# A change to a kernel

A Trainium2 kernel in raw Bass. Each change is traced through the code before it is run; then its result is given, and at the end why.

## The inputs

From the reference program:

~~~python
kernel_name = 'mk_xattn_seq_d4_seqx_r8_5d1ffe'
~~~

The reference program's inputs, by name, type and shape:

~~~text
x: float32 [64, 64, 256]
ctx_2048: float32 [64, 64, 256]
mask_BxS2_bf1: bool [64, 64]
L0_xattn_Wn: float32 [64, 64]
L0_xattn_bn: float32 [64]
L0_xattn_Wm: float32 [64, 64]
L0_xattn_bm: float32 [64]
L0_xattn_Wl: float32 [64, 64]
L0_xattn_bl: float32 [64]
L0_xattn_Wo: float32 [64, 64]
L0_xattn_bo: float32 [64]
L1_xattn_Wq: float32 [256, 256]
L1_xattn_Wk: float32 [256, 256]
L1_xattn_Wv: float32 [256, 256]
L1_xattn_Wo: float32 [256, 256]
L1_xattn_ln_gamma: float32 [256]
L1_xattn_ln_beta: float32 [256]
L1_xattn_gate: float32 [1]
L2_xattn_Wq: float32 [256, 256]
L2_xattn_Wk: float32 [256, 256]
L2_xattn_Wv: float32 [256, 256]
L2_xattn_Wo: float32 [256, 256]
L2_xattn_ln_gamma: float32 [256]
L2_xattn_ln_beta: float32 [256]
L2_xattn_gate: float32 [1]
L3_xattn_w_q: float32 [256, 256]
L3_xattn_w_k: float32 [256, 256]
L3_xattn_w_v: float32 [256, 256]
L3_xattn_w_o: float32 [256, 256]
L3_xattn_alpha: float32 []
~~~

## The kernel

This version passes the check below. Parts that the changes do not touch are left out, as marked.

~~~python
from contextlib import ExitStack
import concourse.bass as bass
from concourse import mybir
F32 = mybir.dt.float32
F32R = mybir.dt.float32r
U8 = mybir.dt.uint8
ALU = mybir.AluOpType
ACT = mybir.ActivationFunctionType
AX_X = mybir.AxisListType.X
P = 128
B, C, D = 64, 64, 256
NH, HD = 16, 16
GB = 8
NG = B // GB
NP = GB // 2
TOK = GB * C
HALF = TOK // 2
NK = D // P
NJ = NH // 2
EPS = 1e-5
VW = HD * 2 + 1
V0W = C + 1
def group_order(front):
    def p(name, i):
        return [("P", name, i)]
    def at(kind, l, *i):
        return [(kind, l, n) for n in i]
    def S(l, i):
        return at("S", l, i)
    def X(l, i):
        return at("X", l, i)
    def T(l, i):
        return at("T", l, i)
    def A(l, i):
        return at("A", l, i)
    def nxt(step):
        return [step] if front else []
# ... lines 38 to 41 left out
    for b in range(2, GB):
        o += S(0, b) + X(0, b - 1) + A(0, b - 2) + T(0, b - 1)
        o += {3: p("K1", 1), 6: p("Q1", 0), 7: X(0, 7) + p("V1", 0)}.get(b, [])
        o += nxt(("ST", b // 2 - 1)) if b % 2 else []
    o += S(1, 0) + A(0, 6) + T(0, 7) + S(1, 1) + X(1, 0) + p("V1", 1) + A(0, 7) + nxt(("ST", 3)) + nxt(("MV", 0))
    o += S(1, 2) + X(1, 1) + p("K2", 0) + S(1, 3) + p("Q1", 1) + T(1, 0) + X(1, 2) + p("K2", 1)
    o += A(1, 0) + S(1, 4) + X(1, 3) + S(1, 5) + T(1, 1) + X(1, 4)
    o += S(1, 6) + A(1, 1) + X(1, 5) + S(1, 7) + T(1, 2) + X(1, 6) + p("V2", 0) + p("AT1", 0)
    o += A(1, 2) + X(1, 7) + p("O1", 0) + T(1, 3) + p("V2", 1) + p("Q2", 0)
    o += A(1, 3) + S(2, 0) + S(2, 1) + X(2, 0) + p("AT1", 1) + p("K3", 0)
    o += S(2, 2) + X(2, 1) + p("O1", 1) + S(2, 3) + T(2, 0) + X(2, 2) + p("K3", 1) + p("Q2", 1)
    o += A(2, 0) + S(2, 4) + X(2, 3) + S(2, 5) + T(2, 1) + X(2, 4)
    o += S(2, 6) + A(2, 1) + X(2, 5) + S(2, 7) + T(2, 2) + X(2, 6) + p("V3", 0) + p("AT2", 0)
    o += A(2, 2) + X(2, 7) + p("O2", 0) + T(2, 3) + p("V3", 1)
    o += A(2, 3) + S(3, 0) + p("AT2", 1) + f[0] + f[1] + p("O2", 1) + X(3, 0) + f[2] + f[3]
    o += S(3, 1) + T(3, 0) + p("XN", 0) + X(3, 1) + f[4] + f[5] + p("XN", 1) + T(3, 1) + p("PV", 0) + f[6] + f[7]
    return o + p("PV", 1) + f[8] + f[9] + f[10] + f[11]
def front_order():
    return [("P", n, i) for n in ("xT", "cT", "nT", "Mn", "Mm", "V0") for i in range(2)]
def prologue_order():
    def p(*names):
        return [("P", n, 0) for n in names]
    f = front_order()
    o = p("W0T") + f[0:2] + [("ST", n) for n in range(NP)] + [("MV", 0)] + p("MS") + f[2:4] + [("NM", 0), ("TG", 0)]
    o += p("Wq1", "Wk1", "Wv1") + f[4:8] + p("Wq2", "Wk2", "Wv2") + [("KB", 1)] + p("Wo3T", "M3", "Wo1", "VW3", "W0")
    o += [("KB", 2)] + p("VB1", "Wo2", "VB2")
    return o + f[8:]
def build(nc, x, ctx_in, mask, w, cst, out):
    ORDER = group_order(True)
    LAST_ORDER = group_order(False)
    PROLOGUE = prologue_order()
    FRONT = front_order()
    SPLIT_WEIGHTS = [s for s in PROLOGUE if s[0] == "P" and s not in FRONT and (s[1][0] == "W" and s[1][1] in "qkv" or s[1] in ("Wo1", "Wo2", "M3", "VW3"))]
    def numbered(order, kind):
        n, at = 0, {}
        for s in order:
            if kind == "A" and s[0] == "A" and s[1] == 0:
                at[s] = n
                n += s[2] % 2
            elif s[0] == kind:
                per = {"T": {1: 2, 2: 2}, "A": {1: 2, 2: 2}}.get(kind, {}).get(s[1], 1)
                at[s] = n
                n += per
        return at, n
    p_at, p_n = numbered(ORDER, "P")
    p_at_last, _ = numbered(LAST_ORDER, "P")
    p_at_pro, p_n_pro = numbered(PROLOGUE, "P")
    s_at, s_n = numbered(ORDER, "S")
    t_at, t_n = numbered(ORDER, "T")
    a_at, a_n = numbered(ORDER, "A")
    assert p_n % 2 == 0 and p_n_pro % 2 == 0 and s_n % 2 == 0 and t_n % 2 == 0 and a_n % 2 == 0
    P_BASE = p_n_pro // 2
    def p_count(g, step, last):
        if g is None:
            n = p_at_pro[step]
            return n % 2, n // 2 + 1
        n = (p_at_last if last else p_at)[step]
        return n % 2, g * (p_n // 2) + (P_BASE + n // 2 + 1)
    def ring_count(g, n, total):
        fills = g * (total // 2) + (n // 2 + 1)
        return n % 2, fills, g * (total // 2) + (n // 2 + 2)
    with ExitStack() as stack:
        def sb(name, shape, dt=F32):
            return stack.enter_context(nc.sbuf_tensor(name, shape, dt))
        def pair_of(name, shape):
            return sb(name + "_hi", shape, F32R), sb(name + "_lo", shape, F32R)
        def sem(name):
            return stack.enter_context(nc.semaphore(name))
        def bank(name):
            return stack.enter_context(nc.psum_tensor(name, [P, 512], F32))
        const = sb("const", [P, 2 * P + 6])
        ident = const[:, 0:P]
        block = const[:, P:2 * P]
        parity = const[:, 2 * P:2 * P + 2]
        own_slot = const[:, 2 * P + 2:2 * P + 6]
        w0_cols = sb("w0_cols", [P, 3])
        w0T = sb("w0T", [P, 3, P])
        wv0 = sb("wv0", [P, P])
        v0_bias = sb("v0_bias", [P, 2, C])
        work = sb("work", [P, 12, NK * D])
        raw = {n: work[:, i, :].rearrange("o (k h) -> o k h", k=NK)
               for i, n in enumerate(("q1", "k1", "v1", "o1", "q2", "k2", "v2", "o2", "q3", "k3", "v3", "o3"))}
        wT = {n: pair_of(f"wT_{n}", [P, NK, D]) for n in ("q1", "k1", "v1", "o1", "q2", "k2", "v2", "o2", "k3", "v3")}
# ... lines 125 to 132 left out
        mask_col = sb("mask_col", [P, B // 2])
# ... lines 134 to 161 left out
        beta_row = kbd[1][:, 0, 0:2].rearrange("p a b c -> p (a b c)").rearrange("p (l h) -> p l h", l=2)
        v2 = [sb(f"v2_{l}", [P, NP, NJ, 2, VW]) for l in (1, 2)]
        qe = work[:, 8:12, :].rearrange("p a b -> p (a b)").rearrange("p (k b q t) -> p k b q t", k=NK, b=GB, q=2)
        negmax = sb("negmax", [P, 2, NJ])
        shifted = sb("shifted", [P, 2, 512])
        wo3T = shifted[:, :, 0:D]
        probs = work[:, 0:4, :]
        probsT = work[:, 4:8, :]
        recip = sb("recip", [P, 2, 8])
        x_scaled = sb("x_scaled", [P, 2, 2, C])
        attn = xT[:].rearrange("t k n -> t (k n)").rearrange("t (p h j d) -> t p h j d", p=NP, h=2, j=NJ)
        attnT = pair_of("attnT", [P, 2, HALF])
        k3T = sb("k3T", [P, NK, TOK])
        v3 = sb("v3", [P, NP, D])
        sums3 = sb("sums3", [P, 2, 2])
        recip3 = sb("recip3", [P, 2, 2])
        probs3 = sb("probs3", [P, NP, 2, C])
        result = sb("result", [P, NP, D])
        v_bias_wide = result[:, 2:4, :].rearrange("p l (m c) -> p l m c", m=NK)
        bias_product = shifted[:, :, D:2 * D]
        bl_wide, bo_row = result[:, 0, 0:P], result[:, 1, 0:C]
        proj = [bank("proj0"), bank("proj1")]
        scores = [bank("scores0"), bank("scores1")]
        turned = [bank("turned0"), bank("turned1")]
        weighted = [bank("weighted0"), bank("weighted1")]
        proj_full, proj_free = [sem(f"proj_full{i}") for i in range(2)], [sem(f"proj_free{i}") for i in range(2)]
        scores_full, scores_free = [sem(f"scores_full{i}") for i in range(2)], [sem(f"scores_free{i}") for i in range(2)]
        turned_full, turned_free = [sem(f"turned_full{i}") for i in range(2)], [sem(f"turned_free{i}") for i in range(2)]
        weighted_full, weighted_free = [sem(f"weighted_full{i}") for i in range(2)], [sem(f"weighted_free{i}") for i in range(2)]
        b0_loaded = sem("b0_loaded")
        w0_loaded, w3_loaded, w1_loaded, w2_loaded = sem("w0_loaded"), sem("w3_loaded"), sem("w1_loaded"), sem("w2_loaded")
        const_loaded, mask_loaded, scales_loaded = sem("const_loaded"), sem("mask_loaded"), sem("scales_loaded")
        group_loaded = sem("group_loaded")
        cleared, w0_ready = sem("cleared"), sem("w0_ready")
        mask_ready, mix_col_ready, mask_sum_ready = sem("mask_ready"), sem("mix_col_ready"), sem("mask_sum_ready")
        tanh_ready, bl_ready = sem("tanh_ready"), sem("bl_ready")
        pool_held, sp_held, dve_held, act_held = sem("pool_held"), sem("sp_held"), sem("dve_held"), sem("act_held")
        sum_columns_ready = sem("sum_columns_ready")
        w_hi, o_sorted_ready = sem("w_hi"), sem("o_sorted_ready")
        stats_ready, mv_ready = sem("stats_ready"), sem("mv_ready")
        ve_ready, rstd_ready, normed = sem("ve_ready"), sem("rstd_ready"), sem("normed")
        mix_step, mix_ready = sem("mix_step"), sem("mix_ready")
        half_ready = sem("half_ready")
        ctx_hi, k_spread, kv_ready = sem("ctx_hi"), sem("k_spread"), sem("kv_ready")
        bias_step, o_bias_ready = sem("bias_step"), sem("o_bias_ready")
        rowmax, exps, recip_ready, state_sum, state_hi, state_split = sem("rowmax"), sem("exps"), sem("recip_ready"), sem("state_sum"), sem("state_hi"), sem("state_split")
        attn_hi, sums_ready, probs3_ready, stored = sem("attn_hi"), sem("sums_ready"), sem("probs3_ready"), sem("stored")
        result_free = sem("result_free")
        x_g = x.rearrange("(g p h) c d -> g (h c) p d", p=NP, h=2)
        c_g = ctx_in.rearrange("(g p h) c d -> g (h c) p d", p=NP, h=2)
        y_g = out.rearrange("(g q p h) c d -> g q (h c) p d", q=2, p=2, h=2)
        m_g = mask.rearrange("(g k) s -> g (k s)", k=GB)
        blk = stack.enter_context(nc.Block())
        def w_in(m):
            return m.rearrange("(k p) h -> p k h", p=P)
        @blk.sync
        def _(sp):
            def hold(signal, n):
                sp.wait_ge(signal, n)
                sp.sem_inc(sp_held, 1)
            def load_group(g):
                sp.dma_start(mrow_u8[:].rearrange("r p k -> r (p k)"),
                             m_g[g].unsqueeze(0).broadcast_to([P, TOK])).then_inc(group_loaded, 16)
                sp.dma_start(x_raw[:], x_g[g]).then_inc(group_loaded, 16)
                sp.dma_start(c_raw[:], c_g[g]).then_inc(group_loaded, 16)
            def iteration(g, last):
                if not last:
                    for i in range(2):
                        hold(proj_full[i], g * (p_n // 2) + P_BASE)
                    hold(normed, g + 1)
                    hold(mix_ready, g + 1)
                    load_group(g + 1)
                for q in range(2):
                    i, n = p_count(g, ("P", "PV", q), last)
                    hold(proj_free[i], n)
                    sp.dma_start(y_g[g, q], result[:, 2 * q:2 * q + 2, :]).then_inc(stored, 16)
                sp.wait_ge(stored, 32 * g + 32)
                sp.sem_inc(result_free, 1)
            sp.dma_start(const[:], cst).then_inc(const_loaded, 16)
            sp.dma_start(mask_u8[:], mask.rearrange("(p h) s -> p (h s)", h=2)).then_inc(mask_loaded, 16)
            load_group(0)
            for n in "qkvo":
                sp.dma_start(raw[n + "1"][:], w_in(w[f"L1_xattn_W{n}"])).then_inc(w1_loaded, 16)
            for l in (1, 2):
                for k in range(NK):
                    sp.dma_start(gamma[:, l - 1, k:k + 1], w[f"L{l}_xattn_ln_gamma"][P * k:P * k + P].unsqueeze(1)).then_inc(scales_loaded, 16)
                sp.dma_start(beta_row[:, l - 1, :], w[f"L{l}_xattn_ln_beta"].unsqueeze(0).broadcast_to([P, D])).then_inc(scales_loaded, 16)
                sp.dma_start(gates[:, l - 1:l], w[f"L{l}_xattn_gate"].unsqueeze(0).broadcast_to([P, 1])).then_inc(scales_loaded, 16)
            sp.dma_start(gates[:, 2:3], w["L3_xattn_alpha"].unsqueeze(0).broadcast_to([P, 1])).then_inc(scales_loaded, 16)
            for n in "qkvo":
                sp.dma_start(raw[n + "2"][:], w_in(w[f"L2_xattn_W{n}"])).then_inc(w2_loaded, 16)
            for i, n in enumerate(("bn", "bm", "bl")):
                sp.dma_start(w0_cols[:, i:i + 1], w[f"L0_xattn_{n}"].unsqueeze(1).unsqueeze(0).broadcast_to([2, C, 1])).then_inc(b0_loaded, 16)
            sp.dma_start(bo_row, w["L0_xattn_bo"].unsqueeze(0).broadcast_to([P, C])).then_inc(b0_loaded, 16)
            sp.sem_inc(result_free, 1)
            with sp.Fori(0, NG - 1) as g:
                iteration(g, False)
            iteration(NG - 1, True)
        @blk.tensor
        def _(pe):
            def split_product(o, lhs, rhs, first, last):
                (lh, ll), (rh, rl) = lhs, rhs
                pe.matmul(o, lh, rh, start=first, stop=False)
                pe.matmul(o, lh, rl, start=False, stop=False)
                return pe.matmul(o, ll, rh, start=False, stop=last)
            def cut(hl, *index):
                return hl[0][index], hl[1][index]
            ALL = slice(None)
            def features_by_tokens(o, wname, m, operand):
                for k in range(NK):
                    mm_ = split_product(o, cut(wT[wname], ALL, k, slice(P * m, P * m + P)), cut(operand, ALL, k, ALL),
                                        k == 0, k == NK - 1)
                return mm_
            def half_group(o, wname, operand):
                for m in range(NK):
                    mm_ = features_by_tokens(o[:, HALF * m:HALF * m + HALF], wname, m, operand)
                return mm_
            def tokens_by_features(o, operand, wname, p):
                for k in range(NK):
                    mm_ = split_product(o, cut(operand, ALL, k, slice(P * p, P * p + P)), cut(wT[wname], ALL, k, ALL),
                                        k == 0, k == NK - 1)
                return mm_
            def wait_copied(g, last, steps, filling=None):
                base = 0 if g is None else g * (p_n // 2)
                need = {}
                for step in steps:
                    bk, n = p_count(None if g is None else 0, step, last)
                    need[bk] = max(need.get(bk, 0), n)
                if filling:
                    bk, n = p_count(None if g is None else 0, filling, last)
                    need[bk] = max(need.get(bk, 0), n - 1)
                for bk, n in need.items():
                    if n:
                        pe.wait_ge(proj_free[bk], base + n)
            def proj_step(g, step, last):
                _, name, i = step
                bk, n = p_count(g, step, last)
                o = proj[bk]
                wait_copied(g, last, [("P", "AT" + name[1], i)] if name in ("O1", "O2") else [], filling=step)
                if name == "xT":
                    if i == 0 and g is None:
                        pe.wait_ge(group_loaded, 48)
                    elif i == 0:
                        pe.wait_ge(group_loaded, g * 48 + 96)
                    for p in range(NP):
                        mm_ = pe.transpose(o[:, P * p:P * p + P], x_raw[:, p, P * i:P * i + P], ident)
                elif name == "cT":
                    for p in range(NP):
                        mm_ = pe.transpose(o[:, P * p:P * p + P], c_raw[:, p, P * i:P * i + P], ident)
                elif name == "nT":
                    if i == 0:
                        pe.wait_ge(normed, 1 if g is None else g + 2)
                        pe.wait_ge(mix_ready, 1 if g is None else g + 2)
                    for p in range(NP):
                        mm_ = pe.matmul(o[:, P * p:P * p + P], c_norm[:, p, P * i:P * i + P], mix[:, p, :],
                                        start=True, stop=True)
                elif name in ("Mn", "Mm"):
                    src, wi = (x_norm, 0) if name == "Mn" else (c_norm, 1)
                    for q in range(2):
                        mm_ = pe.matmul(o[:, D * q:D * q + D], w0T[:, wi, :], src[:, 2 * i + q, :], start=True, stop=True)
                elif name == "V0":
                    for q in range(2):
                        for s in range(2):
# ... lines 325 to 337 left out
                elif name in ("AT1", "AT2"):
                    for q in range(2):
                        p = 2 * i + q
                        for c in range(2):
                            ba, _, na = ring_count(g, a_at[("A", int(name[2]), p)] + c, a_n)
                            pe.wait_ge(weighted_free[ba], na)
                        for h in range(2):
                            mm_ = pe.transpose(o[:, (2 * q + h) * P:(2 * q + h + 1) * P],
                                               attn[:, p, h].rearrange("t j d -> t (j d)"), ident)
                elif name in ("O1", "O2"):
                    mm_ = half_group(o, f"o{name[1]}", attnT)
                elif name == "XN":
                    for q in range(2):
                        p = 2 * i + q
                        for k in range(NK):
                            mm_ = pe.transpose(o[:, D * q + P * k:D * q + P * k + P], state[:, k, P * p:P * p + P], ident)
                elif name == "PV":
                    bt, _, nt = ring_count(g, t_at[("T", 3, i)], t_n)
                    pe.wait_ge(turned_free[bt], nt)
                    for q in range(2):
                        p = 2 * i + q
                        mm_ = pe.matmul(o[:, D * q:D * q + D], probsT[:, i, P * q:P * q + P], v3[:, p, :], start=True, stop=True)
                mm_.then_inc(proj_full[bk], 1)
            def weight_step(step):
                name = step[1]
                bk, n = p_count(None, step, False)
                o = proj[bk]
                wait_copied(None, False, {"W0": [("P", "W0T", 0)], "VW3": [("P", "Wo3T", 0)]}.get(name, []), filling=step)
                if name == "W0T":
                    pe.wait_ge(const_loaded, 16)
                    pe.wait_ge(w0_ready, 2)
                    pe.wait_ge(mask_ready, 1)
                    for i in range(3):
                        pe.transpose(o[:, P * i:P * i + P], w0_bd[:, i, :], ident)
                    mm_ = pe.transpose(o[:, 3 * P:3 * P + B // 2], mask_f[:], ident[0:B // 2, 0:B // 2])
                elif name == "W0":
                    pe.wait_ge(bl_ready, 1)
                    pe.matmul(o[:, 0:P], bl_wide, w0T[:, 2, :], start=True, stop=True)
                    mm_ = pe.matmul(o[:, P:2 * P], w0_bd[:, 3, :], w0T[:, 2, :], start=True, stop=True)
                elif name == "MS":
                    mm_ = pe.matmul(o[:, 0:B // 2], block, mask_col[:], start=True, stop=True)
                elif name == "Wo3T":
                    pe.wait_ge(w3_loaded, 64)
                    for k in range(NK):
                        for m in range(NK):
                            mm_ = pe.transpose(o[:, D * k + P * m:D * k + P * m + P], raw["o3"][:, m, P * k:P * k + P], ident)
                elif name == "M3":
                    for k in range(NK):
                        for m in range(NK):
                            mm_ = pe.matmul(o[:, D * k:D * k + D], raw["k3"][:, m, P * k:P * k + P], raw["q3"][:, m, :],
                                            start=m == 0, stop=m == NK - 1)
                elif name == "VW3":
                    for k in range(NK):
                        for m in range(NK):
                            mm_ = pe.matmul(o[:, D * k:D * k + D], raw["v3"][:, m, P * k:P * k + P], wo3T[:, m, :],
                                            start=m == 0, stop=m == NK - 1)
                elif name in ("VB1", "VB2"):
                    l = int(name[2])
                    pe.wait_ge(bias_step, 2 * l)
                    for m in range(NK):
                        mm_ = pe.transpose(o[:, P * m:P * m + P], v_bias_wide[:, l - 1, m, :], ident)
                else:
                    which, l = name[1], name[2]
                    if which == "q":
                        pe.wait_ge(w1_loaded if l == "1" else w2_loaded, 64)
                    src = raw[which + l] if which != "o" else o_sorted[int(l) - 1]
                    if which == "o":
                        pe.wait_ge(o_sorted_ready, int(l))
                    for k in range(NK):
                        for m in range(NK):
                            mm_ = pe.transpose(o[:, D * k + P * m:D * k + P * m + P], src[:, m, P * k:P * k + P], ident)
                mm_.then_inc(proj_full[bk], 1)
            def scores_step(g, step, last):
                _, l, i = step
                bk, n, _ = ring_count(g, s_at[step], s_n)
                o = scores[bk]
                pe.wait_ge(scores_free[bk], n)
                if l == 0:
                    if i == 0:
                        for r in range(2):
                            pe.wait_ge(proj_free[r], g * (p_n // 2) + (P_BASE - 1))
                    h = C * (i % 2)
                    for u in range(2):
# ... lines 421 to 430 left out
                else:
                    wait_copied(g, last, [("P", "O2", i), ("P", "K3", 0), ("P", "K3", 1)])
                    for q in range(2):
                        p = 2 * i + q
# ... lines 435 to 438 left out
            def turn_step(g, step):
                _, l, i = step
                for c in range(2 if l in (1, 2) else 1):
                    bk, n, _ = ring_count(g, t_at[step] + c, t_n)
                    o = turned[bk]
                    pe.wait_ge(turned_free[bk], n)
                    if l == 0:
                        ba, _, na = ring_count(g, s_at[("S", 0, i)], s_n)
                        pe.wait_ge(scores_free[ba], na)
                        for s in range(2):
# ... lines 449 to 462 left out
            def weighted_step(g, step, last):
                _, l, i = step
                for c in range(2 if l in (1, 2) else 1):
                    n0 = a_at[step] + c
                    bk, n, _ = ring_count(g, n0, a_n)
                    o = weighted[bk]
                    if l or i % 2 == 0:
                        pe.wait_ge(weighted_free[bk], n)
                    bt, _, nt = ring_count(g, t_at[("T", l, i)] + c, t_n)
                    pe.wait_ge(turned_free[bt], nt)
                    if l == 0:
                        if i == 0:
                            for r in range(2):
                                pe.wait_ge(proj_free[r], g * (p_n // 2) + P_BASE)
                        for u in range(2):
                            for s in range(2):
# ... lines 479 to 481 left out
                    else:
                        if l == 1 and i == 0 and c == 0:
                            pe.wait_ge(sum_columns_ready, g + 1)
                        if i % 2 == 0 and c == 0:
                            wait_copied(g, last, [("P", f"V{l}", i // 2)])
                        e = probsT[:, 2 * (i % 2) + c, :].rearrange("k (j t) -> k j t", t=P)
                        for j in range(4):
                            mm_ = pe.matmul(o[:, 2 * VW * j:2 * VW * (j + 1)], e[:, j, :],
                                            v2[l - 1][:, i, 4 * c + j].rearrange("k b v -> k (b v)"), start=True, stop=True)
                    if l or i % 2:
                        mm_.then_inc(weighted_full[bk], 1)
            def iteration(g, last):
                for step in (LAST_ORDER if last else ORDER):
                    if step[0] == "P":
                        proj_step(g, step, last)
                    elif step[0] == "S":
                        scores_step(g, step, last)
                    elif step[0] == "T":
                        turn_step(g, step)
                    elif step[0] == "A":
                        weighted_step(g, step, last)
            for free in scores_free + turned_free + weighted_free:
                pe.sem_inc(free, 1)
            for step in PROLOGUE:
                if step in FRONT:
                    proj_step(None, step, False)
                elif step[0] == "P":
                    weight_step(step)
            pe.wait_ge(cleared, 1)
            with pe.Fori(0, NG - 1) as g:
                iteration(g, False)
            iteration(NG - 1, True)
        @blk.scalar
        def _(act):
            def full(g, step, last):
                bk, n = p_count(g, step, last)
                act.wait_ge(proj_full[bk], n)
                return proj[bk], proj_free[bk]
            def proj_step(g, step, last):
                _, name, i = step
                if name == "xT":
                    o, free = full(g, step, last)
                    act.activation(xT[:, i, :], o[:], ACT.Copy).then_inc(free, 1)
                elif name in ("cT", "nT"):
                    o, _ = full(g, step, last)
                    act.activation((cT if name == "cT" else nT)[0][:, i, :], o[:], ACT.Copy).then_inc(ctx_hi, 1)
                elif name in ("Mn", "Mm"):
                    o, free = full(g, step, last)
                    if g is None:
                        act.wait_ge(b0_loaded, 64)
                    dst, col = (mn, 0) if name == "Mn" else (mm, 1)
                    act.activation(dst[:, 2 * i:2 * i + 2, :], o[:].rearrange("c (q t) -> c q t", q=2), ACT.Identity,
                                   bias=w0_cols[:, col:col + 1]).then_inc(free, 1)
                elif name in ("K1", "K2"):
                    o, free = full(g, step, last)
                    l = int(name[1])
                    act.wait_ge(k_spread, 4 * g + (2 * l - 1 + i))
                    act.activation(k_tmp[:, i, :], o[:], ACT.Identity, bias=k_bias[:, l - 1, i:i + 1]).then_inc(free, 1)
                elif name in ("V1", "V2"):
                    o, free = full(g, step, last)
                    act.sem_inc(act_held, 1)
                    for q in range(2):
                        for h in range(2):
                            rows = slice(C * h, C * h + C)
                            ins = act.activation(v2[int(name[1]) - 1][rows, 2 * i + q, :, h, 0:VW - 1],
                                                 o[rows, D * q:D * q + D].rearrange("k (j v) -> k j v", j=NJ), ACT.Copy,
                                                 scale=mask_col[rows, bass.ds(NP * g + (2 * i + q), 1)])
                    ins.then_inc(free, 1)
                elif name == "K3":
                    o, free = full(g, step, last)
                    act.activation(k3T[:, i, :], o[:], ACT.Copy).then_inc(free, 1)
                elif name == "V3":
                    o, free = full(g, step, last)
                    act.activation(v3[:, 2 * i:2 * i + 2, :], o[:].rearrange("s (q h) -> s q h", q=2), ACT.Copy).then_inc(free, 1)
                elif name in ("Q1", "Q2"):
                    o, free = full(g, step, last)
                    for q in range(2):
                        ins = act.activation(qe[:, :, 4 * i:4 * i + 4, q, :], o[:].rearrange("p (k b t) -> p k b t", k=NK, t=C),
                                             ACT.Identity, scale=parity[:, q:q + 1])
                    ins.then_inc(free, 1)
                elif name in ("AT1", "AT2"):
                    o, _ = full(g, step, last)
                    act.activation(attnT[0][:].rearrange("f q (b t) -> f q b t", t=C),
                                   o[:].rearrange("f (b q t) -> f q b t", q=2, t=C), ACT.Copy).then_inc(attn_hi, 1)
                elif name == "XN":
                    o, free = full(g, step, last)
                    if i == 0:
                        act.wait_ge(result_free, g + 1)
                    act.activation(result[:, 2 * i:2 * i + 2, :], o[:].rearrange("s (q h) -> s q h", q=2), ACT.Copy).then_inc(free, 1)
            def exp_step(g, step):
                _, l, i = step
                bk, _, n = ring_count(g, s_at[("S", l, i)], s_n)
                if l == 0:
                    act.wait_ge(rowmax, 26 * g + (i + 1))
                    for u in range(2):
                        ins = act.activation(probs[:, i % 4, D * u:D * u + D], scores[bk][:, D * u:D * u + D], ACT.Exp,
                                             bias=negmax[:, i % 2, u:u + 1])
                    ins.then_inc(scores_free[bk], 1)
# ... lines 580 to 587 left out
            def turn_step(g, step):
                _, l, i = step
                for c in range(2 if l in (1, 2) else 1):
                    bk, n, _ = ring_count(g, t_at[step] + c, t_n)
                    act.wait_ge(turned_full[bk], n)
                    slot = i % 4 if l == 0 else 2 * (i % 2) + c if l < 3 else i
                    width = 512 if l < 3 else D
                    act.activation(probsT[:, slot, 0:width], turned[bk][:, 0:width], ACT.Copy).then_inc(turned_free[bk], 1)
            def weight_step(step):
                name = step[1]
                if name in ("W0T", "W0", "MS", "VB1", "VB2"):
                    return
                o, free = full(None, step, False)
                v = o[:].rearrange("h (k m) -> h k m", k=NK)
                if name == "Wo3T":
                    act.activation(wo3T, v, ACT.Identity, scale=gates[:, 2:3]).then_inc(free, 1)
                elif name == "M3":
                    act.activation(wT["k3"][0][:], v, ACT.Copy, scale=D ** -0.5).then_inc(w_hi, 1)
                elif name == "VW3":
                    act.activation(wT["v3"][0][:], v, ACT.Copy).then_inc(w_hi, 1)
                else:
                    which, l = name[1], int(name[2])
                    if which == "o":
                        act.activation(wT[which + name[2]][0][:], v, ACT.Identity, scale=tgates[:, l - 1:l]).then_inc(w_hi, 1)
                    elif which == "q":
                        act.activation(wT[which + name[2]][0][:], v, ACT.Copy).then_inc(w_hi, 1)
                    else:
                        for k in range(NK):
                            ins = act.activation(wT[which + name[2]][0][:, k, :], v[:, k, :], ACT.Identity,
                                                 scale=gamma[:, l - 1, k:k + 1])
                        ins.then_inc(w_hi, 1)
            def iteration(g, last):
                for step in (LAST_ORDER if last else ORDER):
                    if step[0] == "P":
                        proj_step(g, step, last)
                    elif step[0] == "X":
                        exp_step(g, step)
                    elif step[0] == "T":
                        turn_step(g, step)
            for i, n in enumerate(("Wn", "Wm", "Wo", "Wl")):
                act.dma_start(w0_raw[:, i, :], w[f"L0_xattn_{n}"].unsqueeze(0).broadcast_to([2, C, C])).then_inc(w0_loaded, 16)
            for step in PROLOGUE:
                if step in FRONT:
                    proj_step(None, step, False)
                elif step[0] == "P":
                    weight_step(step)
# ... lines 634 to 637 left out
            with act.Fori(0, NG - 1) as g:
                iteration(g, False)
            iteration(NG - 1, True)
        @blk.vector
        def _(dve):
            def full(g, step, last):
                bk, n = p_count(g, step, last)
                dve.wait_ge(proj_full[bk], n)
                return proj[bk], proj_free[bk], n
            def split_state(g, h, nth):
                half = slice(HALF * h, HALF * h + HALF)
                dve.tensor_copy(state_hl[0][:], state[:, :, half]).then_inc(state_hi, 1)
                dve.wait_ge(state_hi, 4 * g + (nth + 1))
                dve.tensor_tensor(state_hl[1][:], state[:, :, half], state_hl[0][:].bitcast(F32),
                                  ALU.subtract).then_inc(state_split, 1)
            def proj_step(g, step, last):
                _, name, i = step
                if name == "V0":
                    o, free, _ = full(g, step, last)
                    for q in range(2):
                        b = 4 * i + 2 * q
                        ins = dve.tensor_tensor(v0[:, b:b + 2, :, 0:C].rearrange("k b s c -> k s b c"),
                                                o[:, D * q:D * q + D].rearrange("k (s b c) -> k s b c", s=2, b=2),
                                                v0_bias[:].unsqueeze(1).broadcast_to([P, 2, 2, C]), ALU.add)
                    ins.then_inc(free, 1)
                elif name in ("cT", "nT"):
                    o, free, _ = full(g, step, last)
                    hi, lo = cT if name == "cT" else nT
                    n = 2 * (name == "nT") + i + 1
                    dve.wait_ge(ctx_hi, n if g is None else 4 * g + (4 + n))
                    dve.tensor_tensor(lo[:, i, :], o[:], hi[:, i, :].bitcast(F32), ALU.subtract).then_inc(free, 1)
                elif name in ("AT1", "AT2"):
                    o, free, _ = full(g, step, last)
                    dve.wait_ge(attn_hi, 4 * g + (2 * int(name[2]) - 1 + i))
                    dve.tensor_tensor(attnT[1][:].rearrange("f q (b t) -> f q b t", t=C),
                                      o[:].rearrange("f (b q t) -> f q b t", q=2, t=C),
                                      attnT[0][:].bitcast(F32).rearrange("f q (b t) -> f q b t", t=C),
                                      ALU.subtract).then_inc(free, 1)
                elif name in ("O1", "O2"):
                    o, free, n = full(g, step, last)
                    l = int(name[1])
                    for k in range(NK):
                        half = state[:, k, HALF * i:HALF * i + HALF]
                        ins = dve.scalar_tensor_tensor(out=half, in0=o[:, HALF * k:HALF * k + HALF], scalar=o_bias[:, l - 1, k:k + 1],
                                                       in1=half, op0=ALU.add, op1=ALU.add)
                    ins.then_inc(free, 1)
                    if name == "O1":
                        dve.wait_ge(free, n)
                        split_state(g, i, 2 + i)
                elif name == "PV":
                    o, free, _ = full(g, step, last)
                    bx, nx = p_count(g, ("P", "XN", i), last)
                    dve.wait_ge(proj_free[bx], nx)
                    r = result[:, 2 * i:2 * i + 2, :]
                    dve.tensor_tensor(r, o[:].rearrange("s (q h) -> s q h", q=2), r, ALU.add).then_inc(free, 1)
# ... lines 693 to 722 left out
            def normalise3(g, i):
                e = probs[:, i, 0:P].rearrange("t (q k) -> t q k", q=2)
                dve.wait_ge(exps, 18 * g + (17 + i))
                dve.reduce_sum(sums3[:, i, :], e, AX_X).then_inc(sums_ready, 1)
                dve.wait_ge(sums_ready, 2 * g + (i + 1))
                dve.reciprocal(recip3[:, i, :], sums3[:, i, :]).then_inc(recip_ready, 1)
                dve.wait_ge(recip_ready, 22 * g + (21 + i))
                for h in range(2):
                    rows = slice(C * h, C * h + C)
                    ins = dve.tensor_tensor(probs3[rows, 2 * i:2 * i + 2, h, :], e[rows],
                                            recip3[rows, i, :].unsqueeze(2).broadcast_to([C, 2, C]), ALU.mult)
                ins.then_inc(probs3_ready, 1)
# ... lines 735 to 771 left out
            def stats_step(g, p):
                if p == 0:
                    dve.wait_ge(group_loaded, 48 if g is None else 48 * g + 96)
                for t, src in ((p, x_raw), (NP + p, c_raw)):
                    ins = dve.bn_stats(stats[:, t, :], src[:, p, :])
                ins.then_inc(stats_ready, 1)
            def moments_step(g):
                dve.wait_ge(stats_ready, NP if g is None else NP * g + 2 * NP)
                dve.sem_inc(dve_held, 1)
                for t in range(2 * NP):
                    ins = dve.bn_aggr(mean_var[:, t, :], stats[:, t, :])
                ins.then_inc(mv_ready, 1)
            def sum_columns(g):
                for dst in v2:
                    for h in range(2):
                        rows = slice(C * h, C * h + C)
                        ins = dve.tensor_copy(dst[rows, :, :, h, VW - 1],
                                              mask_col[rows, bass.ds(NP * g, NP)].unsqueeze(2).broadcast_to([C, NP, NJ]))
                ins.then_inc(sum_columns_ready, 1)
            def weight_step(step):
                name = step[1]
                if name == "Wo3T":
                    return
                o, free, n = full(None, step, False)
                if name == "W0T":
                    dve.tensor_copy(mask_col[:], o[:, 3 * P:3 * P + B // 2])
                    dve.tensor_copy(w0T[:], o[:, 0:3 * P].rearrange("a (i b) -> a i b", i=3)).then_inc(free, 1)
                elif name == "W0":
                    dve.tensor_tensor(v0_bias[:], o[:, 0:P].rearrange("k (h c) -> k h c", h=2),
                                      bo_row.unsqueeze(1).broadcast_to([P, 2, C]), ALU.add)
                    dve.tensor_copy(wv0[:], o[:, P:2 * P]).then_inc(free, 1)
                elif name == "MS":
                    dve.tensor_scalar(mask_sum[:], o[:, 0:B // 2], 0.5, None, ALU.max).then_inc(free, 1)
                    dve.wait_ge(free, n)
                    dve.reciprocal(mix_col[:], mask_sum[:]).then_inc(mask_sum_ready, 1)
                    dve.wait_ge(mask_sum_ready, 1)
                    dve.tensor_tensor(mix_col[:], mix_col[:], mask_col[:], ALU.mult).then_inc(mix_col_ready, 1)
                    dve.wait_ge(mix_col_ready, 1)
                elif name in ("VB1", "VB2"):
                    l = int(name[2])
                    dve.tensor_tensor(bias_product[:], raw[f"o{l}"][:], o[:, 0:D].unsqueeze(1).broadcast_to([P, NK, D]),
                                      ALU.mult).then_inc(free, 1)
                    dve.wait_ge(free, n)
                    dve.reduce_sum(o_bias[:, l - 1, :], bias_product[:], AX_X).then_inc(o_bias_ready, 1)
                    dve.wait_ge(o_bias_ready, 2 * l - 1)
                    dve.tensor_scalar(o_bias[:, l - 1, :], o_bias[:, l - 1, :], tgates[:, l - 1:l], None,
                                      ALU.mult).then_inc(o_bias_ready, 1)
                else:
                    v = o[:].rearrange("h (k m) -> h k m", k=NK)
                    key = {"M3": "k3", "VW3": "v3"}.get(name, name[1:])
                    hi, lo = wT[key]
                    dve.wait_ge(w_hi, SPLIT_WEIGHTS.index(step) + 1)
                    for k in range(NK):
                        if name[1] in "kv":
                            scalar = gamma[:, int(name[2]) - 1, k:k + 1]
                        else:
                            scalar = D ** -0.5 if name == "M3" else tgates[:, int(name[2]) - 1:int(name[2])] if name[1] == "o" else 1.0
                        ins = dve.scalar_tensor_tensor(out=lo[:, k, :], in0=v[:, k, :], scalar=scalar, in1=hi[:, k, :].bitcast(F32),
                                                       op0=ALU.mult, op1=ALU.subtract)
                    ins.then_inc(free, 1)
            def iteration(g, last):
                for step in (LAST_ORDER if last else ORDER):
                    if step[0] == "P":
                        proj_step(g, step, last)
                    elif step[0] == "S":
                        scores_step(g, step)
                    elif step[0] == "X" and step[1] == 3:
                        normalise3(g, step[2])
                    elif step[0] == "A":
                        weighted_step(g, step)
                    elif step[0] == "ST":
                        stats_step(g, step[1])
                    elif step[0] == "MV":
                        moments_step(g)
                    elif step[0] == "SC":
                        sum_columns(g)
            def normalise_rows():
                dve.wait_ge(rstd_ready, 1)
                for t in list(range(NP, 2 * NP)) + list(range(NP)):
                    src, dst = (x_raw, x_norm) if t < NP else (c_raw, c_norm)
                    ins = dve.tensor_scalar(dst[:, t % NP, :], src[:, t % NP, :], mean_var[:, t, 0:1], rstd[:, t:t + 1],
                                            ALU.subtract, ALU.mult)
                ins.then_inc(normed, 1)
            def bias_columns(l):
                for n, bias in ((2 * l - 2, k_bias), (2 * l - 1, v_bias)):
                    dve.wait_ge(kv_ready, n + 1)
                    ins = dve.reduce_sum(bias[:, l - 1, :], kv_product[:, n], AX_X)
                ins.then_inc(bias_step, 1)
                dve.wait_ge(bias_step, 2 * l - 1)
                dve.tensor_copy(v_bias_wide[:, l - 1], v_bias[:, l - 1, :].unsqueeze(2).broadcast_to([P, NK, P])).then_inc(bias_step, 1)
# ... lines 862 to 870 left out
            for step in PROLOGUE:
                if step in FRONT:
                    proj_step(None, step, False)
                elif step[0] == "P":
                    weight_step(step)
# ... lines 876 to 887 left out
            with dve.Fori(0, NG - 1) as g:
                iteration(g, False)
            iteration(NG - 1, True)
        @blk.gpsimd
        def _(pool):
            def hold(signal, n):
                pool.wait_ge(signal, n)
                pool.sem_inc(pool_held, 1)
            def spread_keys(g, l, last):
                for i in range(NK):
                    bk, n = p_count(g, ("P", f"K{l}", i), last)
                    pool.wait_ge(proj_free[bk], n)
                    each = [P, GB, 4, C]
                    pool.tensor_tensor(kbd[l - 1][:, i], k_tmp[:, i, :].rearrange("p (b s) -> p b s", s=C).unsqueeze(2).broadcast_to(each),
                                       own_slot.unsqueeze(1).unsqueeze(3).broadcast_to(each), ALU.mult).then_inc(k_spread, 1)
            def deviations(nth):
                hold(mv_ready, nth)
                pool.tensor_scalar(var_eps[:], mean_var[:, :, 1], EPS, None, ALU.add).then_inc(ve_ready, 1)
                pool.wait_ge(ve_ready, nth)
                pool.tensor_tensor(rstd[:], var_eps[:], half_neg[:], ALU.pow).then_inc(rstd_ready, 1)
            def front(g):
                nth = 1 if g is None else g + 2
                hold(group_loaded, 48 * nth)
                pairs = slice(0, NP) if g is None else bass.ds(NP * g + NP, NP)
                each = [P, NP, P]
                if g is None:
                    w0T_bank, n = p_count(None, ("P", "W0T", 0), False)
                    hold(proj_free[w0T_bank], n)
                pool.tensor_scalar(drop_row[:], mrow_u8[:], -1.0, 1.0, ALU.mult, ALU.add).then_inc(mix_step, 1)
                pool.tensor_tensor(mix[:], ident.unsqueeze(1).broadcast_to(each),
                                   mask_col[:, pairs].unsqueeze(2).broadcast_to(each), ALU.mult).then_inc(mix_step, 1)
                if g is None:
                    deviations(nth)
                if g is None:
                    hold(mix_col_ready, 1)
                hold(mix_step, 4 * nth - 2)
                pool.tensor_tensor(drop_row[:], drop_row[:], mix_col[:, pairs].unsqueeze(2).broadcast_to(each),
                                   ALU.mult).then_inc(mix_step, 1)
                pool.wait_ge(mix_step, 4 * nth - 1)
                pool.tensor_tensor(drop_row[:], drop_row[:], block.unsqueeze(1).broadcast_to(each),
                                   ALU.mult).then_inc(mix_step, 1)
                pool.wait_ge(mix_step, 4 * nth)
                pool.tensor_tensor(mix[:], drop_row[:], mix[:], ALU.add).then_inc(mix_ready, 1)
                if g is None:
                    return
                deviations(nth)
                hold(rstd_ready, nth)
                for t in list(range(NP, 2 * NP)) + list(range(NP)):
                    src, dst = (x_raw, x_norm) if t < NP else (c_raw, c_norm)
                    ins = pool.tensor_scalar(dst[:, t % NP, :], src[:, t % NP, :], mean_var[:, t, 0:1], rstd[:, t:t + 1],
                                             ALU.subtract, ALU.mult)
                ins.then_inc(normed, 1)
            for n in "qkvo":
                pool.dma_start(raw[n + "3"][:], w_in(w[f"L3_xattn_w_{n}"])).then_inc(w3_loaded, 16)
            for t in (v2[0], v2[1], probs3):
                pool.memset(t[:], 0.0)
            pool.memset(v0[:, :, :, C], 1.0).then_inc(cleared, 1)
            pool.memset(half_neg[:], -0.5).then_inc(half_ready, 1)
            pool.wait_ge(half_ready, 1)
            front(None)
            pool.wait_ge(scales_loaded, 9 * 16)
            for l, loaded in ((1, w1_loaded), (2, w2_loaded)):
                hold(loaded, 64)
                for m in range(NK):
                    ins = pool.tensor_copy(o_sorted[l - 1][:, m, :].rearrange("o (q j d) -> o q j d", q=2, d=HD),
                                           raw[f"o{l}"][:, m, :].rearrange("o (j q d) -> o q j d", q=2, d=HD))
                ins.then_inc(o_sorted_ready, 1)
                for n, name in enumerate("kv"):
                    pool.tensor_tensor(kv_product[:, 2 * l - 2 + n], raw[f"{name}{l}"][:],
                                       beta_row[:, l - 1, :].unsqueeze(1).broadcast_to([P, NK, D]), ALU.mult).then_inc(kv_ready, 1)
            pool.sem_inc(k_spread, 2)
            with pool.Fori(0, NG - 1) as g:
                spread_keys(g, 1, False)
                front(g)
                spread_keys(g, 2, False)
            for l in (1, 2):
                spread_keys(NG - 1, l, True)
_WEIGHTS = ['L0_xattn_Wn', 'L0_xattn_bn', 'L0_xattn_Wm', 'L0_xattn_bm', 'L0_xattn_Wl', 'L0_xattn_bl', 'L0_xattn_Wo',
            'L0_xattn_bo', 'L1_xattn_Wq', 'L1_xattn_Wk', 'L1_xattn_Wv', 'L1_xattn_Wo', 'L1_xattn_ln_gamma',
# ... lines 967 to 969 left out
def kernel(**inputs):
# ... lines 971 to 973 left out
    from concourse.bass_utils import run_bass_kernel_spmd as _run
    nc = _bacc.Bacc("TRN2", target_bir_lowering=False, num_devices=1)
    arrays = {}
    def dram(name, a):
        a = _np.ascontiguousarray(a)
        arrays[f"in_{name}_dram"] = a
        return nc.dram_tensor(f"in_{name}_dram", a.shape, _mybir.dt.from_np(a.dtype), kind="ExternalInput").ap()
# ... lines 981 to 989 left out
    y = nc.dram_tensor("out_0_dram", (B, C, D), F32, kind="ExternalOutput").ap()
# ... lines 991 to 994 left out
~~~

## The check

Each version is built for the chip and then run in the instruction-level simulator with its race detector on. The run must end, and the outputs must be finite and agree with the reference within bounds. A version can fail by a data race, a semaphore race, a deadlock, NaN or inf, wrong values, a read of memory that it has not written, or a refusal by the build. The simulator fills memory that was never written with NaN and refuses most reads of bytes that still belong to an earlier tile.

## Change 1, to the kernel above

~~~diff
--- before.py
+++ after.py
@@ -89,12 +89,14 @@
     s_at, s_n = numbered(ORDER, "S")
     t_at, t_n = numbered(ORDER, "T")
     a_at, a_n = numbered(ORDER, "A")
-    assert p_n % 2 == 0 and p_n_pro % 2 == 0 and s_n % 2 == 0 and t_n % 2 == 0 and a_n % 2 == 0
-    P_BASE = p_n_pro // 2
+    assert p_n % 2 == 0 and s_n % 2 == 0 and t_n % 2 == 0 and a_n % 2 == 0
+    PRO_FILLS = [(p_n_pro + 7 - i) // 8 for i in range(8)]
+    P_BASE = PRO_FILLS[0]
+    assert P_BASE == PRO_FILLS[1] > 1
     def p_count(g, step, last):
         if g is None:
             n = p_at_pro[step]
-            return n % 2, n // 2 + 1
+            return n % 8, n // 8 + 1
         n = (p_at_last if last else p_at)[step]
         return n % 2, g * (p_n // 2) + (P_BASE + n // 2 + 1)
     def ring_count(g, n, total):
@@ -180,11 +182,11 @@
         v_bias_wide = result[:, 2:4, :].rearrange("p l (m c) -> p l m c", m=NK)
         bias_product = shifted[:, :, D:2 * D]
         bl_wide, bo_row = result[:, 0, 0:P], result[:, 1, 0:C]
-        proj = [bank("proj0"), bank("proj1")]
         scores = [bank("scores0"), bank("scores1")]
         turned = [bank("turned0"), bank("turned1")]
         weighted = [bank("weighted0"), bank("weighted1")]
-        proj_full, proj_free = [sem(f"proj_full{i}") for i in range(2)], [sem(f"proj_free{i}") for i in range(2)]
+        proj = [bank("proj0"), bank("proj1")] + scores + turned + weighted
+        proj_full, proj_free = [sem(f"proj_full{i}") for i in range(8)], [sem(f"proj_free{i}") for i in range(8)]
         scores_full, scores_free = [sem(f"scores_full{i}") for i in range(2)], [sem(f"scores_free{i}") for i in range(2)]
         turned_full, turned_free = [sem(f"turned_full{i}") for i in range(2)], [sem(f"turned_free{i}") for i in range(2)]
         weighted_full, weighted_free = [sem(f"weighted_full{i}") for i in range(2)], [sem(f"weighted_free{i}") for i in range(2)]
@@ -254,6 +256,8 @@
                 sp.dma_start(w0_cols[:, i:i + 1], w[f"L0_xattn_{n}"].unsqueeze(1).unsqueeze(0).broadcast_to([2, C, 1])).then_inc(b0_loaded, 16)
             sp.dma_start(bo_row, w["L0_xattn_bo"].unsqueeze(0).broadcast_to([P, C])).then_inc(b0_loaded, 16)
             sp.sem_inc(result_free, 1)
+            for i in range(8):
+                sp.wait_ge(proj_full[i], PRO_FILLS[i])
             with sp.Fori(0, NG - 1) as g:
                 iteration(g, False)
             iteration(NG - 1, True)
@@ -507,6 +511,8 @@
                     proj_step(None, step, False)
                 elif step[0] == "P":
                     weight_step(step)
+            for i in range(8):
+                pe.wait_ge(proj_free[i], PRO_FILLS[i])
             pe.wait_ge(cleared, 1)
             with pe.Fori(0, NG - 1) as g:
                 iteration(g, False)
@@ -937,11 +943,11 @@
                     ins = pool.tensor_scalar(dst[:, t % NP, :], src[:, t % NP, :], mean_var[:, t, 0:1], rstd[:, t:t + 1],
                                              ALU.subtract, ALU.mult)
                 ins.then_inc(normed, 1)
-            for n in "qkvo":
-                pool.dma_start(raw[n + "3"][:], w_in(w[f"L3_xattn_w_{n}"])).then_inc(w3_loaded, 16)
             for t in (v2[0], v2[1], probs3):
                 pool.memset(t[:], 0.0)
             pool.memset(v0[:, :, :, C], 1.0).then_inc(cleared, 1)
+            for n in "qkvo":
+                pool.dma_start(raw[n + "3"][:], w_in(w[f"L3_xattn_w_{n}"])).then_inc(w3_loaded, 16)
             pool.memset(half_neg[:], -0.5).then_inc(half_ready, 1)
             pool.wait_ge(half_ready, 1)
             front(None)
~~~

### Trace

1. The diff, hunk by hunk.
 - Counting: the evenness assert on `p_n_pro` goes. `PRO_FILLS` is added, `P_BASE` becomes `PRO_FILLS[0]`, and prologue steps map to `n % 8, n // 8 + 1`.
 - Banks: `proj` becomes eight banks, the old two plus `scores`, `turned` and `weighted`. `proj_full` and `proj_free` grow to eight semaphores each.
 - Sync: eight waits on `proj_full[i]` before the loop.
 - Tensor: eight waits on `proj_free[i]` before the loop.
 - GpSimd: the loads of `raw["q3"]` to `raw["o3"]` move behind four memsets.

2. Numbering of the prologue's P steps, from `prologue_order` (ST, MV, NM, TG and KB are not P):
 - W0T 0, xT0 1, xT1 2, MS 3, cT0 4, cT1 5
 - Wq1 6, Wk1 7, Wv1 8, nT0 9, nT1 10, Mn0 11, Mn1 12
 - Wq2 13, Wk2 14, Wv2 15, Wo3T 16, M3 17, Wo1 18, VW3 19
 - W0 20, VB1 21, Wo2 22, VB2 23, Mm0 24, Mm1 25, V0 26 and 27

 So `p_n_pro` is 28. `(28 + 7 - i) // 8` gives 4, 4, 4, 4, 3, 3, 3, 3, which sum to 28. `P_BASE` is 4 and the new assert holds.

3. Do the loop counts still meet the prologue counts? The first loop step on bank 0 has `n = 0`, hence count 4 + 0 + 1 = 5, and `wait_copied` waits for 5 - 1 = 4, the prologue's last fill of that bank. A middle trip adds `g * (p_n // 2)` on both sides. `scores_step` waits for `P_BASE - 1`, which is 3 at g = 0, already covered by the new PE waits. At later g it is one below the total, as the old formula had it. `weighted_step` waits for the full total. On the last trip `p_at_last` numbers the steps, with the same base. The counts close.

4. Can prologue data in banks 2 to 7 be overwritten by the first scores, turned or weighted fill? Those rings start from `pe.sem_inc(free, 1)` and so permit the first fill at once. The line that orders them is `pe.wait_ge(proj_free[i], PRO_FILLS[i])`, placed before `pe.Fori`. Each printed prologue reader increments `free` on its last read. For cT, the DVE waits for `ctx_hi` and then increments; for the split weights, `dve.wait_ge(w_hi, ...)` comes before the incrementing `scalar_tensor_tensor`. At the handover every bank is empty. Closed.

5. Reuse inside the prologue: step 8 (Wv1) takes bank 0 with fill 2, and `filling=step` makes it wait for `proj_free[0]` at 1, the copy of W0T. Step 11 takes bank 3 and waits for MS. Step 27 takes bank 3 with fill 4 and waits for 3, the copy of VW3. Each bank waits for its own previous occupant, so its fills and frees alternate. One wait value cannot be met by two competing increments. No bank conflict follows from reuse.

6. The old two-bank ring also ordered data: filling step n implied that step n - 2 had been copied. Now the implication reaches only n - 8. Which PE steps read SBUF that an earlier prologue copy writes?
 - VW3 reads `wo3T`. It names `("P", "Wo3T", 0)`, giving bank 0 at 3, besides its own fill wait, bank 3 at 2. Covered.
 - W0 reads `w0T`. It names W0T, bank 0 at 1. Covered.
 - nT waits for `normed` and `mix_ready`.
 - Wo1 and Wo2 wait for `o_sorted_ready`; VB1 and VB2 wait for `bias_step`.
 - MS reads `mask_col[:]`: `pe.matmul(o[:, 0:B // 2], block, mask_col[:], start=True, stop=True)`. Its list is `.get(name, [])`, which is empty.

7. Following MS. The printed writer of `mask_col` is the DVE in W0T: `dve.tensor_copy(mask_col[:], o[:, 3 * P:3 * P + B // 2])`. The completion that covers it is `proj_free[0]` reaching 1, posted by the next copy, of `w0T`. In the old code step 2 (xT1) refilled bank 0 and waited for `proj_free[0]` at 1. MS was issued after xT1 on the same queue, so it inherited that wait.

8. The PE's waits up to MS in the new version, by hand:
 - W0T: bank 0, count 1, filling wait 0, skipped by `if n:`. Then `const_loaded`, `w0_ready` and `mask_ready`, which gate the inputs of the transpose, not its copy out.
 - xT0: bank 1, count 1, no filling wait. Then `group_loaded` at 48, posted by input DMAs.
 - xT1: bank 2, count 1, no filling wait. There is no other wait, because `i == 0` is false.
 - MS: bank 3, count 1, no filling wait, no listed step, and no wait in its branch.

 No PE wait in that range is posted by the DVE after its copy. Could `group_loaded` carry the order? Its increments come from `load_group(0)` on the sync queue, which waits for nothing from W0T's copy. Could `mask_ready` carry it? The PE waits for it before producing the very bank that the copy reads, so it precedes the copy.

9. So the PE read of `mask_col` and the DVE write of `mask_col` are unordered. Eight transposes lie between W0T and MS, so the DVE may well finish first in time, but no semaphore says so. The Trainium skill's architecture overview states that the engines run in parallel and synchronise only through semaphores. If the read came early it would find unwritten bytes; either way the pair is a race.

10. Remaining readers. Mn0 reads `w0T`: its bank 3 wait is for MS's free, posted by the DVE after W0T's copies on the same queue, and `mix_ready` hangs on the GpSimd hold of `proj_free[0]`. Covered. Mm0 waits at bank 0 for Wo3T's free and stands later on the same PE queue as Mn0. V0 reads operands in partly omitted lines (325 to 337), which are not guessed at; its fill wait now proves only step 18 copied, not W0 at 20. The loop's weights are covered by the eight PE waits.

11. The moved GpSimd loads. `Wo3T` still waits for `w3_loaded` at 64, and the first reads of `raw["q3"]`, `raw["k3"]` and `raw["v3"]` come behind it on the same PE queue. The memsets touch `v2`, `probs3` and `v0`, none of them in `work`. `cleared` sits on the last memset, with the PE's wait unchanged. The sync waits need only the PE's fills, which depend on nothing behind them in the sync program. No cycle appears.

12. Weighing. Counts, handover and moved loads close. The MS read of `mask_col` has lost its only ordering against the DVE copy, on every schedule, and the race detector is expected to report it at the start of the prologue. An unwritten read is possible only if the timing also goes badly. The forecast is a data race.

Verdict before the run: it fails with a data race (chance of passing: 5 in 100).

### Result

The version failed with a data race.

~~~text
RaceCondition: Single-core race (core 0)
WRITE(mask_col) without proper synchronization with prior op READ(mask_col) which is PE instruction #13, but this WRITE is only synchronized with PE instructions through #4.
Prior Instruction I-173 :  PE Matmult out=[dt.float32@scores1_set:[[512, 128], [1, 32]]] in=[dt.float32@mask_col_set:[[32, 128], [1, 32]], dt.float32@const_set+128:[[262, 128], [1, 128]]] start_tensor_calc=True stop_tensor_calc=True tile_size=(128, 128) tile_position=(0, 0)  update:S[proj_full3]++1
Current Instruction I-2437 : DVE TensorCopy wait:S[proj_full0]>=1 out=[dt.float32@mask_col_set:[[32, 128], [1, 32]]] in=[dt.float32@proj0_set+384:[[512, 128], [1, 32]]] 
~~~

## Trying a fix

Steps 7 to 9 found this fault: I-173 is the MS read into `scores1`, unordered with I-2437's `mask_col` copy. MS needs `proj_free[0]` at 1. Step 10's V0 likely reads W0's `wv0`; it gets a direct wait for that copy too, `proj_free[4]` at 3.

~~~diff
--- before.py
+++ after.py
@@ -302,5 +302,6 @@
                 bk, n = p_count(g, step, last)
                 o = proj[bk]
-                wait_copied(g, last, [("P", "AT" + name[1], i)] if name in ("O1", "O2") else [], filling=step)
+                wait_copied(g, last, [("P", "AT" + name[1], i)] if name in ("O1", "O2") else
+                            [("P", "W0", 0)] if name == "V0" and g is None else [], filling=step)
                 if name == "xT":
                     if i == 0 and g is None:
@@ -367,5 +368,5 @@
                 bk, n = p_count(None, step, False)
                 o = proj[bk]
-                wait_copied(None, False, {"W0": [("P", "W0T", 0)], "VW3": [("P", "Wo3T", 0)]}.get(name, []), filling=step)
+                wait_copied(None, False, {"MS": [("P", "W0T", 0)], "W0": [("P", "W0T", 0)], "VW3": [("P", "Wo3T", 0)]}.get(name, []), filling=step)
                 if name == "W0T":
                     pe.wait_ge(const_loaded, 16)
~~~

MS now waits for the increment on the `w0T` copy, which follows the `mask_col` copy on the DVE queue, so the read is ordered after the write. Both added waits name copies of earlier fills that need nothing from the step that waits for them, so no cycle arises, and later increments of those banks come after the counted ones. The remaining risk is another dependence of the old two-bank ring in a left-out line; that seems less likely than a pass. Chance of passing: 86 in 100.

The patched version passed the check.

The run confirms that the patch closes the race; the patched version was not run on a chip. It cures the fault: MS gives up only its overlap with W0T's copies, and the eight banks stay. The `V0` wait is a guess at lines 325 to 337. It was not tested alone, so its need is unproven.

## Why change 1 failed

The rule comes from the Trainium skill's architecture overview: engines run in parallel and synchronise only through semaphores. A PE read that must see a DVE write to SBUF therefore needs a wait, at the read or earlier on the PE queue, on an increment that is ordered after that write. Before the change, xT1's refill of bank 0 supplied that wait for MS. Without it, a chip could read `mask_col` too early; this was not run there.

The trace in hindsight. The forecast was right, and steps 7 to 9 decided it.

The message settles the missing order. It also lists the READ as the prior op, so step 9's remark that the DVE "may well finish first" gets no support from this run.

Step 10's doubt about V0 rests on left-out lines. It looks only at the fill wait: VB2, ahead of V0 on the PE queue, waits for `bias_step` at 4, which the DVE's `bias_columns(2)` posts. `prologue_order` puts `("KB", 2)` after W0, so that wait may already cover W0's copies; the call of `bias_columns` is not printed. Step 11's claim that `v0` is not in `work` rests on a declaration that is not printed.

To carry over. When a ring of PSUM banks is widened, list each step that reads SBUF written by an earlier step's copy-out, and check that the copy is still ordered before the read, by a wait of the step's own or by another wait ahead of it, because the bank-reuse wait that used to imply it now reaches further back.
